# A change to a kernel

A Trainium2 kernel in raw Bass. Each change is traced through the code before it is run; then its result is given, and at the end why.

## The inputs

The reference program's inputs, by name, type and shape:

~~~text
x: float32 [16, 112, 256]
ctx_1024: float32 [16, 375, 256]
mask_BxS2_bf1: bool [16, 375]
mask_1x1xSxS2_ik1: int32 [1, 1, 112, 375]
g_xattn: float32 [4]
g_ffn: float32 [4]
L0_xattn_wq: float32 [256, 256]
L0_xattn_bq: float32 [256]
L0_xattn_wk: float32 [256, 256]
L0_xattn_bk: float32 [256]
L0_xattn_wv: float32 [256, 256]
L0_xattn_bv: float32 [256]
L0_xattn_ln_g: float32 [256]
L0_xattn_ln_b: float32 [256]
L0_xattn_kan_base_w: float32 [256, 256]
L0_xattn_kan_spline_w: float32 [256, 256, 8]
L0_xattn_kan_spline_scaler: float32 [256, 256]
L0_ffn_Wq: float32 [256, 256]
L0_ffn_routers: float32 [255, 256]
L0_ffn_leaf_keys: float32 [256, 256]
L0_ffn_leaf_values: float32 [256, 256]
L0_ffn_Wout_w: float32 [256, 256]
L0_ffn_Wout_b: float32 [256]
L1_xattn_Wq: float32 [1024, 256]
L1_xattn_Wkv: float32 [2048, 256]
L1_xattn_Wout: float32 [256, 1024]
L1_xattn_b_out: float32 [256]
L1_ffn_w1: float32 [8, 256, 128]
L1_ffn_b1: float32 [8, 128]
L1_ffn_w2: float32 [8, 128, 256]
L1_ffn_b2: float32 [8, 256]
L1_ffn_centroids: float32 [8, 256]
L1_ffn_w_route: float32 [8, 256]
L2_xattn_Wq: float32 [256, 256]
L2_xattn_bq: float32 [256]
L2_xattn_Wk: float32 [256, 256]
L2_xattn_bk: float32 [256]
L2_xattn_Wv: float32 [256, 256]
L2_xattn_bv: float32 [256]
L2_xattn_Wo: float32 [256, 256]
L2_xattn_bo: float32 [256]
L2_ffn_ln_w: float32 [256]
L2_ffn_Wg: float32 [256, 8]
L2_ffn_bg: float32 [8]
L2_ffn_W1a: float32 [8, 256, 1024]
L2_ffn_b1a: float32 [8, 1024]
L2_ffn_W1b: float32 [8, 256, 1024]
L2_ffn_b1b: float32 [8, 1024]
L2_ffn_W2: float32 [8, 1024, 256]
L2_ffn_b2: float32 [8, 256]
L3_xattn_Wq: float32 [256, 256]
L3_xattn_bq: float32 [256]
L3_xattn_Wk: float32 [256, 256]
L3_xattn_bk: float32 [256]
L3_xattn_Wv: float32 [256, 256]
L3_xattn_bv: float32 [256]
L3_xattn_Wo: float32 [256, 256]
L3_xattn_bo: float32 [256]
L3_ffn_w1: float32 [8, 704, 256]
L3_ffn_w2: float32 [8, 256, 704]
L3_ffn_w3: float32 [8, 704, 256]
L3_ffn_new_w1: float32 [1, 704, 256]
L3_ffn_new_w2: float32 [1, 256, 704]
L3_ffn_new_w3: float32 [1, 704, 256]
L3_ffn_gate_weight: float32 [8, 256]
L3_ffn_new_gate_weight: float32 [1, 256]
L3_ffn_gate_bias: float32 [1]
~~~

## The kernel

This version passes the check below. Parts that the changes do not touch are left out, as marked.

~~~python
from contextlib import ExitStack
import numpy as np
import concourse.bass as bass
from concourse import mybir
F32 = mybir.dt.float32
U8 = mybir.dt.uint8
I32 = mybir.dt.int32
ALU = mybir.AluOpType
ACT = mybir.ActivationFunctionType
AX = mybir.AxisListType
P = 128
B, S, D, SK = 16, 112, 256, 375
DC = D // P
KC = 3
KT = SK // KC
EPS = 1e-5
# ... lines 17 to 19 left out
        self.sem, self.per = new(name), per
    def at(self, b, k=0):
        return b * self.per + (k + 1)
def has(b, lag):
    return not isinstance(b, int) or b - lag >= 0
def more(b):
    return not isinstance(b, int) or b < B - 1
def exists(b):
    return not isinstance(b, int) or 0 <= b < B
# ... lines 29 to 38 left out
class Core:
# ... lines 40 to 63 left out
    def inverse_root(self, pool, t):
        return pool.tensor_tensor(t[:], t[:], self.minus_half[:].unsqueeze(1).to_broadcast([S, B, 1]), ALU.pow)
# ... lines 66 to 70 left out
        for dst, src, sem in self.requested:
# ... lines 72 to 74 left out
        for sem in self.spent_sems:
            pool.sem_clear(sem)
class Arena:
    def __init__(self, core, name, width):
        self.room, self.used = core.stack.enter_context(core.nc.sbuf_tensor(name, [P, width], F32)), 0
# ... lines 80 to 82 left out
    def take(self, shape):
        rows, *dims = shape
        begin, self.used = self.used, self.used + int(np.prod(dims))
        part = self.room[0:rows, begin:self.used]
        letters = "abc"[:len(dims)]
        if len(dims) == 1:
            return part
        return part.rearrange(f"p ({' '.join(letters)}) -> p {' '.join(letters)}", **dict(zip(letters, dims)))
class Norm:
    def __init__(self, core, sb, sig):
        self.core = core
        self.mv, self.rstd = sb("mv", [S, B, 2]), sb("rstd", [S, B, 1])
        self.s_mv, self.s_var = sig("ln_mv", 1), sig("ln_var", 1)
        self.ready = sig("rstd_ready", 1).sem
    def on_vector(self, dve):
        for b in range(B):
            dve.bn_aggr(self.mv[:, b, :], self.core.row_stats[:, b, :]).then_inc(self.s_mv.sem, 1)
        dve.wait_ge(self.s_mv.sem, B)
        dve.tensor_scalar(self.rstd[:], self.mv[:, :, 1:2], EPS, None, ALU.add).then_inc(self.s_var.sem, 1)
    def on_gpsimd(self, pool):
        pool.wait_ge(self.s_var.sem, 1)
        self.core.inverse_root(pool, self.rstd).then_inc(self.ready, 1)
def sub_names(ctx, nc, stage):
    sb = lambda n, s, d=F32: ctx.enter_context(nc.sbuf_tensor(f"{stage}_{n}", s, d))
    ps = lambda n, s, d=F32: ctx.enter_context(nc.psum_tensor(f"{stage}_{n}", s, d))
    return sb, ps
SKP = SK + 1
def batches(eng, body, lead, tail):
    body(-1, 1)
    for b in range(lead):
        body(b, b % 2)
    with eng.Fori(lead // 2, B // 2 - 1, 1) as j:
        body(j * 2, 0)
        body(j * 2 + 1, 1)
    for b in range(B - 2, B + tail):
# ... lines 118 to 124 stand in the diff
        [[], [("q", 4), ("k", 4)], [("k", 5), ("k", 6)], [("k", 7)]]],
    2: [[[], [("k", 0)], [("kr", 0)], [("xT",)]],
        [[], [("q", 0)], [("out",)], [("qr", 0)]],
        [[], [("v", 0, 0)], [("v", 1, 0)], [("v", 2, 0)]],
        [[], [("k", 1)], [("kr", 1)], [("rt",)]]],
    3: [[[], [("k", 0)], [("v", 0, 0)], [("xT",)]],
        [[], [("out",)], [("q", 0)], []],
        [[], [("v", 1, 0)], [], []],
        [[], [("k", 1)], [("v", 2, 0)], [("rt",)]]],
}
BANKS, TURNS = 3, 3
LAG = {"k": 1, "kr": 1, "v": 1, "xT": 1, "q": 1, "qr": 1, "qtok": 1, "rt": 0, "turn": 0, "out": -1,
       "oback": -1, "lnt": -1, "kan": -2}
KAN_RES, KAN_VAR, KAN_RESN, KAN_LNT, KAN_DIST, KAN_EARLY = 1, 4, 5, 7, (8, 9), 10
KAN_SILU, KAN_CUBE1, KAN_LATE = 0, (1, 2), 3
KAN_TANH, KAN_ABS, KAN_ACTS_EARLY = 0, (1, 2), 3
KAN_NEAR2, KAN_NEAR1, KAN_SQ1, KAN_ACTS_LATE = (0, 1), (2, 4), (3, 5), 6
KAN_SQ2, KAN_CUBE2, KAN_BASES, KAN_POOLS = (0, 2), (1, 3), (4, 5), 6
def attention_stage(core, layer, heads, hd, scale, rope=False, mask=None, kan=False, moe=None):
    nc, dram = core.nc, core.dram
    x_all, ident, gate = core.x_all, core.ident, core.gates[:, layer:layer + 1]
    tag = f"a{layer}"
    DQ = heads * hd
    QC = DQ // P
    name = lambda n: f"L{layer}x_{n}"
    GH = 4
    NG = heads // GH
    WIDE = P // max(hd, 32)
    late = layer != 1
    divided = late and not kan
    cycles = CYCLES[layer]
    lead, tail = (4, 2) if kan else (2, 1)
    ring, places = [], 0
    for i in range(NG):
        for pos in range(TURNS + 1):
            for u in ([("turn", i, pos - 1)] if pos else []) + cycles[i][pos]:
                if u[0] != "rest":
                    ring.append((u, places % BANKS))
                places += 1
    assert places % BANKS == 0
    bank_of = dict(ring)
    jobs = [u for u, _ in ring if LAG[u[0]] == 1]
    index_of = {j: i for i, j in enumerate(jobs)}
    plain = lambda u: u[0] in ("k", "kr", "v", "xT", "qtok") or (u[0] == "q" and layer == 1)
    on_bank = {r: [j for j in jobs if plain(j) and bank_of[j] == r] for r in range(BANKS)}
# ... lines 170 to 174 left out
    OC = heads * hd // P
    o_parts = 2 if hd == 64 else 1
    o_blocks = OC // o_parts
    with ExitStack() as ctx:
# ... lines 179 to 195 left out
        if hd == 16:
            halves = room([P, 2])
            small += [(halves, "halves")]
        if kan:
# ... lines 200 to 216 left out
        for part, signal in ((small, s_small), (weights, s_w)):
            for dst, what in part:
                src = dram[name(what)]
                if what in ("bqrow", "bvrow", "bo"):
                    src = src.to_broadcast([S, D])
# ... lines 222 to 224 left out
        if kan:
# ... lines 226 to 233 left out
        qT = sb("qT", [P, 2, 2 if hd == 16 else 1, QC, S])
        kT = sb("kT", [P, 2, QC, SK])
        VW = max(hd, 32)
        v = sb("v", [KT, 2, KC, heads, VW])
        probs = sb("probs", [S, 2, GH, SKP])
        pT = sb("pT", [KT, 2, GH * KC, S])
        negmax = sb("negmax", [S, heads])
        rowsum = sb("rowsum", [S, 2, heads])
        rinv = sb("rinv", [S, heads])
        oT = sb("oT", [P, OC, S])
        if divided:
            rexp = sb("rexp", [S, heads, hd])
# ... lines 246 to 250 left out
        if hd == 16:
# ... lines 252 to 260 left out
        if kan:
            qtok = sb("qtok", [S, 2, D])
            res = sb("res", [S, D])
            stats2, mv2, rstd2 = sb("stats2", [S, 6]), sb("mv2", [S, 2]), sb("rstd2", [S, 1])
# ... lines 265 to 268 left out
            dist = sb("dist", [P, DC, 8, S])
            near2, near1 = sb("near2", [P, DC, 8, S]), sb("near1", [P, DC, 8, S])
# ... lines 271 to 273 left out
        full_ps = ps("full_ps", [P, BANKS, 512])
# ... lines 275 to 280 left out
        s_scores = sig("scores_ready", heads)
        s_max = sig("max_ready", heads if mask else heads // 2)
        s_probs = sig("probs_ready", heads)
# ... lines 284 to 287 left out
        s_scaled = sig("probs_scaled", heads)
# ... lines 289 to 301 left out
        if hd == 16:
# ... lines 303 to 306 left out
        if kan:
            s_setup = sig("setup", 1)
            s_k1, s_k2 = sig("kan_dve_early", KAN_EARLY), sig("kan_dve_late", KAN_LATE)
            s_ka1, s_ka2 = sig("kan_act_early", KAN_ACTS_EARLY), sig("kan_act_late", KAN_ACTS_LATE)
            s_kp = sig("kan_pool", KAN_POOLS)
            s_pow2 = sig("rstd2_ready", 1)
            s_oback = sig("o_turned", 1)
# ... lines 314 to 316 left out
        def copied(u, b):
            kind = u[0]
            if plain(u):
                r = bank_of[u]
# ... lines 321 to 333 left out
            if kind == "oback":
                return s_k1.sem, s_k1.at(b, KAN_RES - 1)
            if kind == "lnt":
                return s_k1.sem, s_k1.at(b, KAN_LNT)
            return s_x.sem, s_x.at(b)
        def ahead(t, par, i):
            if i + 1 < NG:
                return [(t, par, i + 1)] if exists(t) else []
            return [(t + 1, 1 - par, 0)] if exists(t + 1) else []
# ... lines 343 to 346 left out
        def head(i, a):
            return 8 * (i // 2) + 2 * a + i % 2 if hd == 16 else i * GH + a
        def uses_at(t, i, pos):
            return [u for u in cycles[i][pos] if u[0] != "rest" and exists(t + LAG[u[0]])]
        def v_of(par, t, part):
            if hd == 16:
                pairs = v[:, par, t].rearrange("p h w -> p (h w)").rearrange("p (j a d) -> p j a d", a=4, d=16)
                return pairs[:, :, 0::3, :]
            h = v_width // hd
            return v[:, par, t, part * h:(part + 1) * h, 0:hd]
        def v_job(job_ps):
            if hd == 16:
                return job_ps[0:KT, 0:v_width].rearrange("p (j e d) -> p j e d", e=2, d=16)
            return job_ps[0:KT, 0:v_width].rearrange("p (h d) -> p h d", d=hd)
        def q_of(par, n):
            if hd == 16:
                r = 32 * ((n % 8) // 2)
                return qT[r:r + 32, par, n % 2, n // 8, :], r, 32, n // 8
            at = n * hd
            return qT[at % P:at % P + hd, par, 0, at // P, :], at % P, hd, at // P
        with nc.Block() as block:
            @block.sync
            def _(sp):
                if mask == "scores":
                    sp.dma_start(mask_in[:, 0, :], dram["mask_scores"]).then_inc(s_maskin[0].sem, 16)
                def load(b, par, known):
# ... lines 373 to 376 left out
                    if mask == "keys":
# ... lines 378 to 380 left out
                        sp.dma_start(mask_in[:, par, :], dram["mask_keys"][b].to_broadcast([S, SK])).then_inc(s_maskin[par].sem, 16)
# ... lines 382 to 390 left out
            def _(pool):
# ... lines 392 to 404 left out
                def spread(b):
                    pool.wait_ge(s_rinv.sem, s_rinv.at(b))
                    pool.sem_inc(s_tick[3].sem, 1)
                    pool.tensor_copy(rexp[:], rinv[:].unsqueeze(2).to_broadcast([S, heads, hd])).then_inc(s_rexp.sem, 1)
                def kan_early(b):
                    pool.wait_ge(s_k1.sem, s_k1.at(b, KAN_VAR))
                    pool.tensor_tensor(rstd2[:], rstd2[:], core.minus_half[:], ALU.pow).then_inc(s_pow2.sem, 1)
                def square(b, c):
                    pool.wait_ge(s_ka2.sem, s_ka2.at(b, KAN_NEAR2[c]))
                    pool.sem_inc(s_tick[3].sem, 1)
                    pool.tensor_tensor(sq2[:, c], near2[:, c], near2[:, c], ALU.mult).then_inc(s_kp.sem, 1)
                def cube(b, c):
                    pool.wait_ge(s_kp.sem, s_kp.at(b, KAN_SQ2[c]))
                    pool.sem_inc(s_tick[3].sem, 1)
                    pool.tensor_tensor(near2[:, c], sq2[:, c], near2[:, c], ALU.mult).then_inc(s_kp.sem, 1)
                def add_bases(b, c):
                    pool.wait_ge(s_k2.sem, s_k2.at(b, KAN_CUBE1[c]))
                    pool.wait_ge(s_kp.sem, s_kp.at(b, KAN_CUBE2[c]))
                    if has(b, 1):
                        pool.wait_ge(s_out.sem, s_out.at(b - 1))
                    pool.sem_inc(s_tick[3].sem, 1)
                    pool.tensor_tensor(bases[:, c], near2[:, c], near1[:, c], ALU.add).then_inc(s_kp.sem, 1)
                def kan_body(t, par):
                    if exists(t - 2):
# ... lines 429 to 438 stand in the diff
                def body(t, par):
                    if exists(t + 1):
                        power(t + 1)
                    if rope and exists(t + 1):
                        rope_add(t + 1, 1 - par, 0)
                    if exists(t + 1):
                        if isinstance(t, int) and t == -1:
                            pool.wait_ge(s_bo.sem, 3 if late else 1)
                        add_bias(t + 1)
                    if divided and exists(t):
                        spread(t)
                    if rope and exists(t + 1):
                        rope_add(t + 1, 1 - par, 1)
                if kan:
                    power(0)
                batches(pool, kan_body if kan else body, lead, tail)
            @block.tensor
            def _(pe):
                pe.wait_ge(s_w.sem, 16 * len(weights))
                pe.wait_ge(s_small.sem, 16 * len(small))
                def bank_free(u, t):
                    k = ring.index((u, bank_of[u]))
                    for back in range(1, len(ring) + 1):
                        before, bank = ring[(k - back) % len(ring)]
                        b = t + LAG[before[0]] - (back > k)
                        if bank == bank_of[u] and exists(b):
                            pe.wait_ge(*copied(before, b))
                            break
                def run_use(u, t, par):
                    kind, b = u[0], t + LAG[u[0]]
                    par = par if LAG[kind] % 2 == 0 else 1 - par
                    use_ps = full_ps[:, bank_of[u], :]
# ... lines 471 to 479 left out
                    elif kind == "v":
                        if u == kv[0]:
                            in_ctx(pe, b, par)
                        _, k, part = u
                        for c in range(DC):
                            mm = pe.matmul(use_ps[0:KT, 0:v_width], ctxT[:, par, c, k * KT:(k + 1) * KT],
                                           wv[:, c, part * v_width:(part + 1) * v_width],
# ... lines 487 to 504 left out
                    elif kind == "qtok":
# ... lines 506 to 520 left out
                    elif kind == "oback":
# ... lines 522 to 524 left out
                        mm.then_inc(s_oback.sem, 1)
                    elif kind == "lnt":
                        pe.wait_ge(s_k1.sem, s_k1.at(b, KAN_RESN))
# ... lines 528 to 532 left out
                def kan_output(b, kan_ps):
                    if isinstance(b, int) and b == 0:
                        pe.wait_ge(s_setup.sem, 4 + DC)
                    pe.wait_ge(s_k2.sem, s_k2.at(b, KAN_SILU))
                    for c in range(DC):
                        pe.matmul(kan_ps, silu[:, c, :], base_w[:, c, :], start=(c == 0), stop=False)
                    for c in range(DC):
                        pe.wait_ge(s_kp.sem, s_kp.at(b, KAN_BASES[c]))
# ... lines 541 to 544 left out
                def scores(b, par, i):
# ... lines 546 to 550 left out
                    else:
                        needed = [("k", chunk), ("k", chunk + 1), ("q", chunk // 4 * 4)]
                        last_on = {bank_of[u]: u for u in sorted(needed, key=index_of.get)}
                        for u in last_on.values():
                            pe.wait_ge(*copied(u, b))
                    if i == 0:
                        if hd == 16:
# ... lines 558 to 569 left out
                def turn(b, i, k):
# ... lines 571 to 577 left out
                    for j in used:
                        a, t = divmod(j, KC)
                        mm = pe.transpose(full_ps[0:KT, bank_of["turn", i, k], (j % 4) * S:(j % 4 + 1) * S],
                                          probs[:, i % 2, a, t * KT:(t + 1) * KT], ident[0:S, 0:S])
                    mm.then_inc(s_turned.sem, 1)
                def pv(b, par, i):
# ... lines 584 to 591 left out
                    first, last = (i % 2 == 0, i % 2 == 1) if hd == 16 else (True, True)
                    for a0 in range(0, GH, WIDE):
                        block = i // 2 if hd == 16 else (i * GH + a0) // WIDE % 4
# ... lines 595 to 600 left out
                def body(t, par):
                    for i in range(NG):
                        for group in ahead(t, par, i):
                            scores(*group)
                        for group in behind(t, par, i):
                            pv(*group)
# ... lines 607 to 611 left out
                if hd == 16:
# ... lines 613 to 620 left out
            def _(act):
                act.wait_ge(s_small.sem, 16 * len(small))
                def copy_use(u, t, par):
# ... lines 624 to 627 left out
                    use_ps = full_ps[:, bank_of[u], :]
# ... lines 629 to 641 left out
                    elif kind == "v":
                        _, k, part = u
                        if hd == 16 and isinstance(b, int) and b < 2:
                            act.wait_ge(s_zero.sem, 1)
                        act.activation(v_of(par, k, part), v_job(use_ps), ACT.Copy).then_inc(free, 1)
                    elif kind == "xT":
                        if has(b, 1):
                            act.wait_ge(*job([j for j in jobs if j[0] in ("q", "qr", "qtok")][-1], b - 1))
# ... lines 650 to 655 left out
                    elif hd == 16:
# ... lines 657 to 665 left out
                def exps(b, par, i, which):
                    for a in which:
                        n, m = head(i, a), i * GH + a
                        act.wait_ge(s_max.sem, s_max.at(b, m if mask else m // 2))
                        src = masked[:, i % 2, a, :] if mask else sc_ps[:, a, 0:SK]
                        act.activation(probs[:, i % 2, a, 0:SK], src, ACT.Exp, bias=negmax[:, m:m + 1],
                                       scale=-1.0 if mask else 1.0,
                                       accum_out=rowsum[:, par, n:n + 1]).then_inc(s_probs.sem, 1)
                def copy_turn(b, i):
                    act.wait_ge(s_turned.sem, s_turned.at(b, TURNS * i))
                    act.activation(pT[:, i % 2, 0:4, :], full_ps[0:KT, bank_of["turn", i, 0], 0:4 * S]
                                   .rearrange("p (j s) -> p j s", j=4), ACT.Copy).then_inc(s_pTc[0].sem, 1)
                def copy_o(b, part):
                    act.wait_ge(s_pv.sem, s_pv.at(b, (part + 1) * NG // o_parts - 1))
                    if has(b, 1):
                        used = s_oback if kan else s_out
                        act.wait_ge(used.sem, used.at(b - 1))
                    act.activation(oT[:, part * o_blocks:(part + 1) * o_blocks, :],
                                   o_ps[:, 0:o_blocks * S].rearrange("p (c s) -> p c s", c=o_blocks),
                                   ACT.Copy).then_inc(s_o.sem, 1)
                def near(b, c, dst, reach):
                    act.wait_ge(s_ka1.sem, s_ka1.at(b, KAN_ABS[c]))
                    act.activation(dst[:, c], dist[:, c], ACT.Relu, scale=-1.0, bias=reach).then_inc(s_ka2.sem, 1)
                def near_two(b, c):
                    if has(b, 1):
                        act.wait_ge(s_kp.sem, s_kp.at(b - 1, KAN_BASES[c]))
                    near(b, c, near2, 2.0)
# ... lines 693 to 738 stand in the diff
                        groups = ahead(t, par, i)
                        for group in groups:
                            exps(*group, (0, 1))
                        if exists(t):
                            copy_turn(t, i)
                        for group in groups:
                            exps(*group, (2, 3))
                        if i == 0 and not divided and exists(t - 1):
                            copy_o(t - 1, o_parts - 1)
                        if o_parts == 2 and i == NG // 2 and exists(t):
                            copy_o(t, 0)
                        for pos in range(1, TURNS + 1):
                            copies(t, par, i, pos)
                if kan:
                    act.wait_ge(s_setup.sem, 2)
                batches(act, kan_body if kan else body, lead, tail)
            @block.vector
            def _(dve):
                dve.wait_ge(s_small.sem, 16 * len(small))
                def hold(sem, value):
                    dve.wait_ge(sem, value)
                    dve.sem_inc(s_tick[1].sem, 1)
                if hd == 16:
                    dve.memset(v[:], 0.0).then_inc(s_zero.sem, 1)
                if mask == "scores":
# ... lines 764 to 767 left out
                if kan:
                    dve.tensor_tensor(bqrow[:], bqrow[:], bvrow[:], ALU.add).then_inc(s_setup.sem, 1)
                    dve.tensor_scalar(bqs[:], bq[:], scale, None, ALU.mult).then_inc(s_setup.sem, 1)
                elif divided:
                    dve.tensor_copy(bvb[:], bv[:].unsqueeze(2).to_broadcast([P, OC, S])).then_inc(s_bo.sem, 1)
# ... lines 773 to 780 left out
                def norm_stats(b):
                    dve.bn_stats(stats[:], x_all[:, b, :]).then_inc(s_ln.sem, 1)
                    hold(s_ln.sem, s_ln.at(b, 0))
                    dve.bn_aggr(mv[:], stats[:]).then_inc(s_ln.sem, 1)
                    dve.wait_ge(s_ln.sem, s_ln.at(b, 1))
                    dve.tensor_scalar(rstd[:], mv[:, 1:2], EPS, None, ALU.add).then_inc(s_ln.sem, 1)
# ... lines 787 to 792 left out
                def make_mask(b, par):
                    in_ctx(dve, b, par, s_maskin)
                    if has(b, 2):
                        dve.wait_ge(s_max.sem, s_max.at(b - 2, heads - 1))
                    dve.tensor_scalar(mask_add[:, par, :], mask_in[:, par, :], 1.0, FLT_MAX, ALU.subtract, ALU.mult)\
                        .then_inc(s_mask.sem, 1)
                def copy_use(u, t, par):
                    if on_scalar(u) or u[0] in ("oback", "lnt"):
# ... lines 801 to 803 left out
                    use_ps = full_ps[:, bank_of[u], :]
                    free = copied(u, b)[0]
                    if kind == "out":
                        update(b, use_ps)
                        return
                    if kind == "kan":
# ... lines 810 to 826 left out
                    elif kind == "v":
                        _, k, part = u
                        dve.tensor_copy(v_of(par, k, part), v_job(use_ps)).then_inc(free, 1)
                    else:
                        dve.tensor_tensor(qtok[:, par, :], use_ps[0:S, 0:D], bqrow[:], ALU.add).then_inc(free, 1)
                def halve_q(b, par):
# ... lines 833 to 840 left out
                    if has(b, 2):
                        dve.wait_ge(s_scores.sem, s_scores.at(b - 2, heads - 1))
# ... lines 843 to 845 left out
                def row_max(b, par, i):
                    if mask == "keys" and i == 0:
                        dve.wait_ge(s_mask.sem, s_mask.at(b))
                    for a in range(GH) if mask else range(GH // 2):
                        m = i * GH + a
                        if mask:
                            hold(s_scores.sem, s_scores.at(b, m))
                            bias = mask_add[:, par if mask == "keys" else 0, :]
                            dve.tensor_tensor_reduce(out=masked[:, i % 2, a, :], in0=sc_ps[:, a, 0:SK], in1=bias,
                                                     scale=-1.0, scalar=FLT_MAX, op0=ALU.add, op1=ALU.min,
                                                     accum_out=negmax[:, m:m + 1]).then_inc(s_max.sem, 1)
                        else:
                            m = i * GH + 2 * a
                            dve.wait_ge(s_scores.sem, s_scores.at(b, m + 1))
                            dve.tensor_reduce(negmax[:, m:m + 2], sc_ps[:, 2 * a:2 * a + 2, 0:SK], AX.X, ALU.max,
                                              negate=True).then_inc(s_max.sem, 1)
                def invert(b, par):
                    dve.wait_ge(s_probs.sem, s_probs.at(b, heads - 1))
                    dve.reciprocal(rinv[:], rowsum[:, par, :]).then_inc(s_rinv.sem, 1)
                def scale_probs(b, par, i):
                    m = i * GH
                    dve.wait_ge(s_probs.sem, s_probs.at(b, m + GH - 1))
                    dve.reciprocal(rinv[:, m:m + GH], rowsum[:, par, m:m + GH]).then_inc(s_rinv.sem, 1)
                    hold(s_rinv.sem, s_rinv.at(b, i))
                    for a in range(GH):
                        dve.tensor_scalar(probs[:, i % 2, a, :], probs[:, i % 2, a, :], rinv[:, m + a:m + a + 1], None,
                                          ALU.mult).then_inc(s_scaled.sem, 1)
                def copy_turn(b, i, k):
                    dve.wait_ge(s_turned.sem, s_turned.at(b, TURNS * i + k))
                    dve.tensor_copy(pT[:, i % 2, 4 * k:4 * (k + 1), :], full_ps[0:KT, bank_of["turn", i, k], 0:4 * S]
                                    .rearrange("p (j s) -> p j s", j=4)).then_inc(s_pTc[1].sem, 1)
                def divide_o(b):
                    dve.wait_ge(s_pv.sem, s_pv.at(b, NG - 1))
                    dve.wait_ge(s_rtc.sem, s_rtc.at(b))
                    if has(b, 1):
                        dve.wait_ge(s_out.sem, s_out.at(b - 1))
                    dve.tensor_tensor(oT[:], o_ps[:, 0:OC * S].rearrange("p (c s) -> p c s", c=OC), rt[:], ALU.mult)\
                        .then_inc(s_o.sem, 1)
                def update(b, use_ps):
                    dve.wait_ge(s_out.sem, s_out.at(b))
                    if not kan:
                        dve.wait_ge(s_biased.sem, s_biased.at(b))
                    dve.scalar_tensor_tensor(out=x_all[:, b, :], in0=use_ps[0:S, 0:D], scalar=gate,
                                             in1=x_all[:, b, :], op0=ALU.mult, op1=ALU.add).then_inc(s_x.sem, 1)
# ... lines 890 to 909 stand in the diff
                            .then_inc(s_k1.sem, 1)
                    if part == 2:
                        dve.wait_ge(s_lnt.sem, s_lnt.at(b))
                        ln_ps = full_ps[:, bank_of[("lnt",)], :]
                        for c in range(DC):
                            dve.tensor_scalar(lnT[:, c, :], ln_ps[:, c * S:(c + 1) * S], lng[:, c:c + 1],
                                              lnb[:, c:c + 1], ALU.mult, ALU.add).then_inc(s_k1.sem, 1)
                        dve.wait_ge(s_k1.sem, s_k1.at(b, KAN_LNT))
                        if has(b, 1):
                            dve.wait_ge(s_ka2.sem, s_ka2.at(b - 1, KAN_NEAR1[1]))
                        for c in range(DC):
                            distance(c)
                def distance(c):
                    dve.scalar_tensor_tensor(
                        out=dist[:, c], in0=lnT[:, c, :].unsqueeze(1).to_broadcast([P, 8, S]), scalar=2.5,
                        in1=centers[:].unsqueeze(2).to_broadcast([P, 8, S]),
                        op0=ALU.mult, op1=ALU.subtract).then_inc(s_k1.sem, 1)
                def kan_silu(b):
                    if has(b, 1):
                        dve.wait_ge(s_out.sem, s_out.at(b - 1))
                    dve.wait_ge(s_ka1.sem, s_ka1.at(b, KAN_TANH))
                    dve.scalar_tensor_tensor(out=silu[:], in0=bend[:], scalar=1.0, in1=lnT[:], op0=ALU.add,
                                             op1=ALU.mult).then_inc(s_k2.sem, 1)
                def kan_cube(b, c):
                    dve.wait_ge(s_ka2.sem, s_ka2.at(b, KAN_SQ1[c]))
                    dve.scalar_tensor_tensor(out=near1[:, c], in0=sq1[:, c], scalar=-4.0,
                                             in1=near1[:, c], op0=ALU.mult, op1=ALU.mult).then_inc(s_k2.sem, 1)
                def copies(t, par, i, pos):
                    for u in uses_at(t, i, pos):
                        copy_use(u, t, par)
                def kan_body(t, par):
                    if isinstance(t, int) and t == 0:
# ... lines 942 to 976 stand in the diff
                    if exists(t - 2):
                        row_stats(t - 2)
                def body(t, par):
                    for i in range(NG):
                        groups = ahead(t, par, i)
                        for group in groups:
                            row_max(*group)
                        if i == 0 and divided and exists(t - 1):
                            divide_o(t - 1)
                        if divided and i == NG - 1 and exists(t):
                            invert(t, par)
                        if hd == 16 and i == 2 and exists(t + 1):
                            halve_q(t + 1, 1 - par)
                        if i == 0 and exists(t + 1):
                            if moe and isinstance(t, int) and t + 1 < lead:
                                dve.wait_ge(moe.x_in, 16 * (t + 2))
                            norm_stats(t + 1)
                        copies(t, par, i, 1)
                        if exists(t):
                            copy_turn(t, i, 1)
                        if i == 0 and exists(t + 1):
                            norm_apply(t + 1)
                            if mask == "keys":
                                make_mask(t + 1, 1 - par)
                        copies(t, par, i, 2)
                        if exists(t):
                            copy_turn(t, i, 2)
                        copies(t, par, i, 3)
                        if not late:
                            for group in groups:
                                scale_probs(*group)
                        if i == NG - 1 and exists(t - 1):
                            row_stats(t - 1)
                def kan_setup():
# ... lines 1011 to 1014 left out
                    for c in range(DC):
                        dve.tensor_tensor(spline_w[:, c], spline_w[:, c],
                                          scaler[:, c, :].unsqueeze(1).to_broadcast([P, 8, D]),
                                          ALU.mult).then_inc(s_setup.sem, 1)
                if kan:
                    norm_stats(0)
                    norm_apply(0)
                batches(dve, kan_body if kan else body, lead, tail)
def setup_stage(core):
    nc = core.nc
    core.x_rest_in = core.lasting("x_rest_in")
# ... lines 1026 to 1028 left out
    with nc.Block() as block:
        @block.sync
        def _(sp):
            sp.dma_start(core.gates[:], core.dram["gates"].to_broadcast([S, 8])).then_inc(s_g, 16)
# ... lines 1033 to 1048 left out
def tree_stage(core):
# ... lines 1050 to 1054 left out
    with ExitStack() as ctx:
# ... lines 1056 to 1086 left out
        with nc.Block() as block:
# ... lines 1088 to 1173 left out
            def _(dve):
# ... lines 1175 to 1181 left out
                def tree(g):
# ... lines 1183 to 1185 left out
                    for level in range(LEVELS):
# ... lines 1187 to 1194 left out
                        else:
                            ins = dve.tensor_tensor(below, paths[level - 1][:].unsqueeze(3)
                                                    .to_broadcast([S, 2, n, 2]), here, ALU.mult)
# ... lines 1198 to 1219 left out
class Plan:
# ... lines 1221 to 1225 left out
    def __init__(self, core, ctx, layer, E):
# ... lines 1227 to 1230 left out
        self.part = sb("part", [P, T])
# ... lines 1232 to 1234 left out
def route_stage(core, layer, E, moe):
# ... lines 1236 to 1241 left out
    with ExitStack() as ctx:
# ... lines 1243 to 1249 left out
        else:
# ... lines 1251 to 1256 left out
            loads += [(bg[:], dram[name("gate_bias")]), (number[:], dram[f"numbers{E}"].to_broadcast([S, E])),
                      (below[:], dram["below"]), (limits[:], dram["limits"].to_broadcast([S, LIMITS])),
                      (before[:], dram[f"before{E}"].to_broadcast([S, E * E])),
                      (tile_no[:], dram[f"tile_no{E}"]), (slot_no[:], dram["slot_no"].to_broadcast([S, P])),
                      (first_no[:], dram[f"first_no{E}"].to_broadcast([S, T])),
# ... lines 1262 to 1288 left out
            at, place = sb("at", [S, B, 8], mybir.dt.uint32), sb("place", [S, B, 8])
# ... lines 1290 to 1319 left out
        with nc.Block() as block:
# ... lines 1321 to 1441 left out
            def _(dve):
# ... lines 1443 to 1496 left out
                def done(ins):
                    steps[0] += 1
                    ins.then_inc(s_rt.sem, 1)
                    dve.wait_ge(s_rt.sem, steps[0])
                over_experts = lambda t: t.unsqueeze(2).to_broadcast([S, B, E])
# ... lines 1502 to 1523 left out
                else:
# ... lines 1525 to 1528 left out
                    every = number[:].unsqueeze(1).to_broadcast([S, B, E])
# ... lines 1530 to 1556 left out
                    counts = now[:, 2 * B - 1, :].unsqueeze(2).to_broadcast([S, E, LIMITS])
                    done(dve.tensor_tensor(over[:], counts, limits[:].unsqueeze(1).to_broadcast([S, E, LIMITS]),
                                           ALU.is_gt))
                    done(dve.tensor_reduce(tiles_of[:], over[:], AX.X, ALU.add))
                    done(dve.tensor_tensor(earlier[:], before[:], tiles_of[:].unsqueeze(1).to_broadcast([S, E, E]),
# ... lines 1562 to 1564 left out
                    done(dve.tensor_tensor(passed[:], tile_no[:].unsqueeze(2).to_broadcast([1, T, E]),
                                           ends[0:1].unsqueeze(1).to_broadcast([1, T, E]), ALU.is_ge))
# ... lines 1567 to 1572 left out
                    done(dve.tensor_tensor(new[:], new[:], first[:].unsqueeze(1).to_broadcast([S, 2 * B, E]), ALU.add))
# ... lines 1574 to 1579 left out
                    by_tile = lambda t: t.unsqueeze(2).to_broadcast([S, 2 * B, T])
                    done(dve.tensor_tensor(in_tile[:, :, 0, :], first_no[:].unsqueeze(1).to_broadcast([S, 2 * B, T]),
                                           by_tile(high[:]), ALU.is_equal))
                    for k in range(2):
                        dve.tensor_tensor(in_tile[:, k * B:(k + 1) * B, 1, :], in_tile[:, k * B:(k + 1) * B, 0, :],
                                          token[:].unsqueeze(2).to_broadcast([S, B, T]), ALU.mult)
                    done(dve.tensor_tensor(in_tile[:, :, 2, :], in_tile[:, :, 0, :],
                                           by_tile(share[:].rearrange("s k b -> s (k b)")), ALU.mult))
                    for c in range(0, 2 * B, SPOTS):
                        dve.tensor_tensor(at_slot[:, c:c + SPOTS, :],
                                          slot_no[:].unsqueeze(1).to_broadcast([S, SPOTS, P]),
                                          low[:, c:c + SPOTS].unsqueeze(2).to_broadcast([S, SPOTS, P]),
# ... lines 1592 to 1595 left out
                    dve.tensor_copy(plan.part[:], part_ps)
# ... lines 1597 to 1602 left out
def small_experts_stage(core, moe):
    nc, dram, x_all = core.nc, core.dram, core.x_all
    E = 8
    with ExitStack() as ctx:
# ... lines 1607 to 1621 left out
        with nc.Block() as block:
# ... lines 1623 to 1628 left out
            def groups(eng, body):
# ... lines 1630 to 1633 left out
            def _(pe):
# ... lines 1635 to 1654 left out
                groups(pe, body)
            @block.scalar
            def _(act):
# ... lines 1658 to 1665 left out
                groups(act, body)
            @block.vector
            def _(dve):
# ... lines 1669 to 1678 left out
                groups(dve, body)
    moe.stack.close()
def experts_stage(core, layer, E, F, moe, out=None):
# ... lines 1682 to 1694 left out
    with ExitStack() as ctx:
# ... lines 1696 to 1734 left out
        with nc.Block() as block:
# ... lines 1736 to 1760 left out
            def _(sp):
                if biased:
                    sp.dma_start(ln_w[:], dram[name("ln_w")]).then_inc(s_ln.sem, 16)
                def load(t, par):
# ... lines 1765 to 1775 left out
                    if biased:
                        sp.dma_start(b2[:, par], dram[name("b2")][bass.ds(e, 1), :].to_broadcast([P, D]))\
# ... lines 1778 to 1829 left out
            def _(act):
# ... lines 1831 to 1838 left out
                def body(t, par):
# ... lines 1840 to 1850 left out
                    if biased:
# ... lines 1852 to 1854 left out
                        act.activation(b2_part[:, par, :], b2[:, par, :], ACT.Copy, scale=plan.part[:, bass.ds(t, 1)])\
# ... lines 1856 to 1862 left out
            def _(dve):
                def body(t, par):
# ... lines 1865 to 1879 left out
                    part = plan.part[:, bass.ds(t, 1)]
                    if biased:
                        dve.wait_ge(s_b2.sem, s_b2.at(t))
                        dve.scalar_tensor_tensor(out=y_out[:, par, :], in0=y_ps[:, par, 0:D], scalar=part,
                                                 in1=b2_part[:, par, :], op0=ALU.mult, op1=ALU.add)\
                            .then_inc(s_y.sem, 1)
                    else:
                        dve.tensor_scalar(y_out[:, par, :], y_ps[:, par, 0:D], part, None, ALU.mult)\
# ... lines 1888 to 1893 left out
def flamingo(nc, dram, out):
    with ExitStack() as stack:
        core = Core(nc, dram, stack)
        moe = [None] + [Moe() for _ in range(3)]
        todo = [
            attention_stage(core, 0, heads=8, hd=32, scale=D ** -0.5, kan=True),
            tree_stage(core),
            attention_stage(core, 1, heads=16, hd=64, scale=64 ** -0.5, mask="keys"),
            route_stage(core, 1, 8, moe[1]),
            small_experts_stage(core, moe[1]),
            attention_stage(core, 2, heads=16, hd=16, scale=0.25, rope=True),
            route_stage(core, 2, 8, moe[2]),
            experts_stage(core, 2, 8, 1024, moe[2]),
            attention_stage(core, 3, heads=16, hd=16, scale=0.25, mask="scores", moe=moe[2]),
# ... lines 1908 to 2008 left out
~~~

## The check

Each version is built for the chip and then run in the instruction-level simulator with its race detector on. The run must end, and the outputs must be finite and agree with the reference within bounds. A version can fail by a data race, a semaphore race, a deadlock, NaN or inf, wrong values, a read of memory that it has not written, or a refusal by the build. The simulator fills memory that was never written with NaN and refuses most reads of bytes that still belong to an earlier tile.

## Change 1, to the kernel above

~~~diff
--- before.py
+++ after.py
@@ -118,7 +118,7 @@
         body(b, b % 2)
 CYCLES = {
     0: [[[("xT",)], [("k", 0)], [("q", 0), ("oback",)], [("v", 0, 0), ("k", 1)]],
-        [[], [("lnt",)], [("kan",)], [("v", 1, 0), ("qtok",), ("v", 2, 0), ("rest",)]]],
+        [[], [], [("lnt",), ("kan",)], [("v", 1, 0), ("qtok",), ("v", 2, 0), ("rest",)]]],
     1: [[[], [("v", 0, 0), ("v", 0, 1)], [("v", 1, 0)], [("v", 1, 1)]],
         [[], [("v", 2, 0), ("v", 2, 1)], [("out",)], [("xT",)]],
         [[], [("k", 0), ("q", 0)], [("k", 1), ("k", 2)], [("k", 3)]],
@@ -429,10 +429,11 @@
                         for c in range(DC):
                             square(t - 2, c)
                             cube(t - 2, c)
+                    if exists(t - 2):
+                        add_bases(t - 2, 0)
                     if exists(t - 1):
                         kan_early(t - 1)
                     if exists(t - 2):
-                        add_bases(t - 2, 0)
                         add_bases(t - 2, 1)
                     if exists(t + 2):
                         power(t + 2)
@@ -693,46 +694,48 @@
                 def square(b, c):
                     act.wait_ge(s_ka2.sem, s_ka2.at(b, KAN_NEAR1[c]))
                     act.activation(sq1[:, c], near1[:, c], ACT.Square).then_inc(s_ka2.sem, 1)
-                def kan_early(b):
+                def bend_over(b):
                     act.wait_ge(s_k1.sem, s_k1.at(b, KAN_LNT))
                     act.activation(bend[:], lnT[:], ACT.Tanh, scale=0.5).then_inc(s_ka1.sem, 1)
-                    for c in range(DC):
-                        act.wait_ge(s_k1.sem, s_k1.at(b, KAN_DIST[c]))
-                        act.activation(dist[:, c], dist[:, c], ACT.Abs).then_inc(s_ka1.sem, 1)
+                def absolute(b, c):
+                    act.wait_ge(s_k1.sem, s_k1.at(b, KAN_DIST[c]))
+                    act.activation(dist[:, c], dist[:, c], ACT.Abs).then_inc(s_ka1.sem, 1)
+                def near_one(b, c):
+                    if has(b, 1):
+                        act.wait_ge(s_kp.sem, s_kp.at(b - 1, KAN_BASES[c]))
+                    near(b, c, near1, 1.0)
                 def copies(t, par, i, pos):
                     for u in uses_at(t, i, pos):
                         copy_use(u, t, par)
                 def kan_body(t, par):
                     groups = ahead(t, par, 0)
                     copies(t, par, 0, 0)
-                    if exists(t - 2):
-                        near(t - 2, 0, near1, 1.0)
-                        square(t - 2, 0)
+                    if exists(t):
+                        copy_turn(t, 0)
+                    if exists(t - 1):
+                        copy_o(t - 1, 0)
                     for group in groups:
                         exps(*group, (0, 1))
-                    if exists(t - 1):
-                        copy_o(t - 1, 0)
-                    if exists(t):
-                        copy_turn(t, 0)
+                    copies(t, par, 0, 1)
                     for group in groups:
-                        exps(*group, (2, 3))
-                    copies(t, par, 0, 1)
-                    if exists(t - 2):
-                        near(t - 2, 1, near1, 1.0)
-                        square(t - 2, 1)
+                        exps(*group, (2,))
                     copies(t, par, 0, 2)
+                    for group in groups:
+                        exps(*group, (3,))
                     copies(t, par, 0, 3)
                     groups = ahead(t, par, 1)
-                    for group in groups:
-                        exps(*group, (0, 1))
                     if exists(t):
                         copy_turn(t, 1)
                     for group in groups:
-                        exps(*group, (2, 3))
+                        exps(*group, (0, 1, 2, 3))
                     if exists(t - 1):
-                        kan_early(t - 1)
-                        near_two(t - 1, 0)
-                        near_two(t - 1, 1)
+                        bend_over(t - 1)
+                        for c in range(DC):
+                            absolute(t - 1, c)
+                            near_two(t - 1, c)
+                        for c in range(DC):
+                            near_one(t - 1, c)
+                            square(t - 1, c)
                     copies(t, par, 1, 3)
                 def body(t, par):
                     for i in range(NG):
@@ -890,20 +893,21 @@
                 def row_stats(b):
                     hold(s_x.sem, s_x.at(b))
                     dve.bn_stats(core.row_stats[:, b, :], x_all[:, b, :]).then_inc(s_stats.sem, 1)
-                def kan_early(b, par, part):
+                def kan_residual(b):
+                    dve.wait_ge(s_oback.sem, s_oback.at(b))
+                    back_ps = full_ps[0:S, bank_of[("oback",)], 0:D].rearrange("s (h d) -> s h d", d=hd)
+                    dve.tensor_tensor(res[:].rearrange("s (h d) -> s h d", d=hd), back_ps,
+                                      rinv[:].unsqueeze(2).to_broadcast([S, heads, hd]), ALU.mult).then_inc(s_k1.sem, 1)
+                def kan_variance(b, par):
                     def done(ins, k):
                         ins.then_inc(s_k1.sem, 1)
                         hold(s_k1.sem, s_k1.at(b, k))
-                    if part == 0:
-                        dve.wait_ge(s_oback.sem, s_oback.at(b))
-                        back_ps = full_ps[0:S, bank_of[("oback",)], 0:D].rearrange("s (h d) -> s h d", d=hd)
-                        dve.tensor_tensor(res[:].rearrange("s (h d) -> s h d", d=hd), back_ps,
-                                          rinv[:].unsqueeze(2).to_broadcast([S, heads, hd]), ALU.mult).then_inc(s_k1.sem, 1)
-                        dve.wait_ge(s_k1.sem, s_k1.at(b, 0))
-                        done(dve.tensor_tensor(res[:], res[:], qtok[:, par, :], ALU.add), KAN_RES)
-                        done(dve.bn_stats(stats2[:], res[:]), KAN_RES + 1)
-                        done(dve.bn_aggr(mv2[:], stats2[:]), KAN_RES + 2)
-                        dve.tensor_scalar(rstd2[:], mv2[:, 1:2], EPS, None, ALU.add).then_inc(s_k1.sem, 1)
+                    dve.wait_ge(s_k1.sem, s_k1.at(b, 0))
+                    done(dve.tensor_tensor(res[:], res[:], qtok[:, par, :], ALU.add), KAN_RES)
+                    done(dve.bn_stats(stats2[:], res[:]), KAN_RES + 1)
+                    done(dve.bn_aggr(mv2[:], stats2[:]), KAN_RES + 2)
+                    dve.tensor_scalar(rstd2[:], mv2[:, 1:2], EPS, None, ALU.add).then_inc(s_k1.sem, 1)
+                def kan_early(b, par, part):
                     if part == 1:
                         dve.wait_ge(s_pow2.sem, s_pow2.at(b))
                         dve.tensor_scalar(resn[:], res[:], mv2[:, 0:1], rstd2[:, 0:1], ALU.subtract, ALU.mult)\
@@ -942,35 +946,37 @@
                         kan_setup()
                     for group in ahead(t, par, 0):
                         row_max(*group)
+                    if exists(t - 2):
+                        kan_cube(t - 2, 0)
                     if exists(t):
                         copy_turn(t, 0, 1)
-                    if exists(t - 2):
-                        kan_silu(t - 2)
                     if exists(t - 1):
-                        kan_early(t - 1, 1 - par, 0)
+                        kan_residual(t - 1)
                     if exists(t):
                         copy_turn(t, 0, 2)
+                    if exists(t - 1):
+                        kan_variance(t - 1, 1 - par)
                     if exists(t - 2):
-                        kan_cube(t - 2, 0)
+                        kan_cube(t - 2, 1)
+                        kan_silu(t - 2)
+                    for group in ahead(t, par, 1):
+                        row_max(*group)
                     if exists(t - 1):
                         kan_early(t - 1, 1 - par, 1)
-                    for group in ahead(t, par, 1):
-                        row_max(*group)
-                    if exists(t - 2):
-                        kan_cube(t - 2, 1)
                     if exists(t):
                         copy_turn(t, 1, 1)
-                        invert(t, par)
                     if exists(t - 1):
                         kan_early(t - 1, 1 - par, 2)
+                    if exists(t):
+                        invert(t, par)
                     if exists(t + 2):
                         if isinstance(t, int) and t == -1:
                             dve.wait_ge(core.x_rest_in.sem, 16)
                         norm_stats(t + 2)
+                    if exists(t - 2):
+                        update(t - 2, full_ps[:, bank_of[("kan",)], :])
                     if exists(t):
                         copy_turn(t, 1, 2)
-                    if exists(t - 2):
-                        update(t - 2, full_ps[:, bank_of[("kan",)], :])
                     if exists(t + 2):
                         norm_apply(t + 2)
                     copies(t, par, 1, 3)
~~~

### Trace

**1. The diff, hunk by hunk.**
- `CYCLES[0]`: `("lnt",)` moves from i=1 pos 1 to pos 2, before `("kan",)`. This touches `ring`, `bank_of` and the PE order.
- Pool `kan_body`: `add_bases(t-2, 0)` moves before `kan_early(t-1)`. It touches `s_kp`, `s_pow2`, `s_k2`, `bases` and `near1`.
- ACT: `kan_early` is split into `bend_over` and `absolute`. `near_one` gains a wait on `s_kp`, and near1/sq1 for t-1 are now made at the end of body t. The exps are split and `copy_turn`/`copy_o` move earlier. It touches `s_ka1`, `s_ka2`, `near1`, `sq1`, `dist`.
- DVE helpers: part 0 of `kan_early` is split into `kan_residual` and `kan_variance` (`s_k1`, `res`, `stats2`, `mv2`, `rstd2`).
- DVE `kan_body`: new order of cubes, silu, row_max, residual, invert, update and turn copies (`s_k2`, `silu`, `near1`, `rinv`, `oT` consumers, banks).

**2. Banks.** Counting places: xT 0, turn00 1, k0 2, turn01 3, q0 4, oback 5, turn02 6, v0 7, k1 8, turn10 9. Before the change lnt was 10 (bank 1) and turn11 was 11 (bank 2). Now turn11 is 10 (bank 1), lnt 11 (bank 2), kan 12 (bank 0), turn12 13 (bank 1), v1 14, qtok 15, v2 16, rest 17. The total is 18, so `assert places % BANKS == 0` holds. `bank_free` derives its waits from `ring`: lnt waits for k1's copy, turn12 for turn11's, v1 for lnt's (`s_k1.at(b, KAN_LNT)`). The readers take banks by name, so every reuse is still guarded.

**3. `s_ka1` and `s_ka2` counts.** Each batch now issues Tanh, Abs 0, Abs 1 on `s_ka1`: indices 0, 1, 2, equal to `KAN_TANH, KAN_ABS = 0, (1, 2)`. On `s_ka2` the order is near2[0], near2[1], near1[0], sq1[0], near1[1], sq1[1]: 0 to 5, equal to `KAN_NEAR2 = (0, 1)`, `KAN_NEAR1 = (2, 4)`, `KAN_SQ1 = (3, 5)`. They agree.

**4. `s_k1` and `s_kp` counts.** Residual 0, sum 1, bn_stats 2, bn_aggr 3, variance add 4, resn 5, lnT 6 and 7, dist 8 and 9, total 10 = `KAN_EARLY`. On Pool: square 0, cube 1, square 2, cube 3, add 4, add 5. `kan_early` in between increments only `s_pow2`. Both sequences match.

**5. `s_k2` counts.** The increments are one in `kan_silu` and one per `kan_cube`. The old order in a body was silu, cube 0, cube 1, which fits `KAN_SILU, KAN_CUBE1, KAN_LATE = 0, (1, 2), 3`. The new body runs `kan_cube(t - 2, 0)`, then later `kan_cube(t - 2, 1)` and `kan_silu(t - 2)`. For batch b the values become 3b+1 for cube 0, 3b+2 for cube 1, 3b+3 for silu. No hunk changes the constants line; the hunk headers go from 118 to 429 with no offset, so it stands as before.
The waits that use it are:
- Pool `add_bases(b, c)`: `s_k2.at(b, KAN_CUBE1[c])` is 3b+2 for c=0 and 3b+3 for c=1. Each value now comes after the cube it needs, merely later than necessary.
- PE `kan_output`: `pe.wait_ge(s_k2.sem, s_k2.at(b, KAN_SILU))` is 3b+1, now met by cube 0, two DVE instructions before silu is written.

The question is whether anything else orders the silu write before `pe.matmul(kan_ps, silu[:, c, :], ...)`.

**6. Middle trips.** In body t=2, PE runs `lnt` for batch 1 just before `kan` for batch 0. That lnt waits on `s_k1.at(1, KAN_RESN)`, and DVE issues resn(1) (`kan_early` part 1) after silu(0). If a later DVE completion is taken to cover earlier ones, the read is ordered here by accident. The same cover exists for t=2 to 16, where batch t-1 exists.

**7. Last trip.** `batches` with tail 2 ends with t in 14..17. At t=17, b=15 for kan (LAG -2), while lnt would be batch 16: `exists(16)` is false, so `uses_at` drops it. The turns of batch 17 are absent too. On PE, `bank_free(("kan",), 17)` walks back on bank 0: turn10, turn02, turn01, xT and the previous qtok do not exist, and the previous kan is batch 14, giving a wait on `s_x.at(14)`, an update done in body 16. The next wait is `s_k2 >= 46`. Nothing else stands before the matmuls on silu; `s_kp.at(15, KAN_BASES[c])` comes only after them.
On DVE in body 17: no row_max, then cube(15,0) raises `s_k2` to 46, then cube(15,1), then silu(15) raises it to 48. The remaining waits are `s_ka2.at(15, KAN_SQ1[1])`, already met in ACT's body 16, and silu's own. So PE may read silu at 46 while DVE is still in cube(15,1), a pass over 8·112 = 896 elements per partition, before overwriting silu. The Trainium skill's architecture page says engines run in parallel and synchronise only through semaphores. No semaphore orders this DVE write with this PE read, and PE would also take batch 14's silu values.

**8. near1, sq1 and dist reuse.** `near_one(t-1, c)` waits for `s_kp.at(t-2, KAN_BASES[c])`; that add waited for cube c (step 5), so both near1 and sq1 of t-2 are free. `distance(c)` waits for `s_ka2.at(b - 1, KAN_NEAR1[1])`, after which dist has no readers. Closed.

**9. Deadlock.** PE's k1 (bank 2 after oback) needs `kan_residual`, which DVE issues after only row_max, cube(t-2,0) and copy_turn(t,0,1); all three depend on earlier PE work or ACT's previous body. `copy_turn(t,1,2)` now follows `update(t-2)`, which needs PE's kan at pos 2, before turn12 at pos 3. That kan needs Pool's add 1, after `kan_early(t-1)` waiting on the variance, which DVE issues earlier. ACT's `near_one` waits on the same Pool adds. No cycle appears in the printed lines; the PE pos loop (607 to 611) is left out.

**10. rinv and qtok.** `invert(t)` still follows `kan_residual(t-1)` on DVE, behind `kan_variance`'s wait for `s_k1.at(b, 0)`, and `qtok` is rewritten only by the later `copies(t, par, 1, 3)`, behind the hold on `s_k1` after its read. Closed.

**11. Weighing.** One fault remains: the `KAN_SILU` wait now names cube 0's increment, and at t=17 no other wait covers the read of `silu`. It occurs on every schedule, because the ordering is missing however the timing falls. The wait's values still come from one engine in order, so it is not a semaphore race. The race detector should report an unordered write and read of `silu` before any output is compared; without it, the stale batch 14 values would be wrong values. The forecast is a data race.

Verdict before the run: it fails with a data race (chance of passing: 4 in 100).

### Result

The version failed with a data race.

~~~text
RaceCondition: Single-core race (core 0)
READ(a0_silu) without proper synchronization with prior op WRITE(a0_silu) which is DVE instruction #470, but this READ is only synchronized with DVE instructions through #468.
Prior Instruction I-2965 : DVE TensorScalarPtr wait:S[a0_kan_act_early]>=46 out=[dt.float32@a0_silu_set:[[224, 128], [1, 224]]] in=[dt.float32@a0_bend_set:[[224, 128], [1, 224]], 1, dt.float32@a0_lnT_set:[[224, 128], [1, 224]]] op0=AluOpType.add reverse0=False op1=AluOpType.mult reverse1=False apply_transpose=False is_tensor_scalar_addr=False is_scalar_tensor_tensor=True is_tensor_tensor_scan=False negate_second_output=False  update:S[a0_kan_dve_late]++1
Current Instruction I-1646 :  PE Matmult wait:S[a0_kan_dve_late]>=46 out=[dt.float32@a0_full_ps_set:[[1536, 112], [1, 256]]] in=[dt.float32@attention_room_set+1546:[[10204, 128], [1, 256]], dt.float32@a0_silu_set:[[224, 128], [1, 112]]] start_tensor_calc=True stop_tensor_calc=False tile_size=(128, 128) tile_position=(0, 0) 
~~~

## Trying a fix

Step 7 found it: the PE `Matmult` waits for `a0_kan_dve_late` >= 46, which cube 0 supplies as DVE #468; #470 is the write of `a0_silu`. The constants must name the new order. Renumbering them cures the PE wait and both `add_bases` waits while keeping the cubes first.

~~~diff
--- before.py
+++ after.py
@@ -137,5 +137,5 @@
        "oback": -1, "lnt": -1, "kan": -2}
 KAN_RES, KAN_VAR, KAN_RESN, KAN_LNT, KAN_DIST, KAN_EARLY = 1, 4, 5, 7, (8, 9), 10
-KAN_SILU, KAN_CUBE1, KAN_LATE = 0, (1, 2), 3
+KAN_SILU, KAN_CUBE1, KAN_LATE = 2, (0, 1), 3
 KAN_TANH, KAN_ABS, KAN_ACTS_EARLY = 0, (1, 2), 3
 KAN_NEAR2, KAN_NEAR1, KAN_SQ1, KAN_ACTS_LATE = (0, 1), (2, 4), (3, 5), 6
~~~

For batch 15 PE now waits for 48, the increment of silu itself, and Pool waits for 46 and 47, each the cube it reads. The total stays 3. No new cycle should arise: `add_bases(b, 1)` already waited for 3b+3, and the same group on PE needs that add. `near_one` still follows the cube through `s_kp`. What remains is a fault behind the first one, in left-out lines or in the output comparison, which looks unlikely. Chance of passing: 92 in 100.

The patched version passed the check.

The run confirms the renumbering: the check passes, `lnt` move and later silu included. The patch cures the fault by making the PE wait count silu's own increment. It keeps the new order and gives up no part of the change. The two `add_bases` waits were safe but late, and the same line makes them exact; no run tested that part alone, and the patched version was not run on a chip.

## Why change 1 failed

A wait on a counted semaphore whose increments sit on one engine's compute instructions covers that engine's compute instructions up to the increment that brings it to the awaited value, and none after it; this follows from `at` and the race report. Before the change `kan_silu` ran before both cubes in its body, so index 0 was its own increment. A chip would be exposed too: the Trainium skill's architecture page says engines run in parallel and synchronise only through semaphores, so PE could read batch 14's or half-written `silu`.

The trace in hindsight. Step 5 found the cause and step 7 decided it. Steps 2, 3 and 4 hold on a recount: 18 places in the ring, divisible by 3, the bank list, and the `s_ka2`, `s_k1` and `s_kp` indices. One phrase of step 5 is too broad: cube 0 comes two DVE instructions before silu only at t=17, while in the middle trips the turn copies, the residual and the variance can also stand between them. The count of two holds for the increments of `s_k2`, so the conclusion stands.

Step 6 left open whether a later DVE wait covers silu. The report names a value that belongs to batch 15, not an earlier batch's, which supports that it does. Step 9 rested partly on the left-out PE position loop, and the first run ended in a race, so it alone did not settle the absence of deadlock. The patched version, with the same instruction order and other `s_k2` wait values, passed, which shows no deadlock in the simulator for that version.

To carry over. When instructions that increment one counted semaphore are reordered, recompute every index constant that names one of them, and test the last trip, where a neighbouring wait that covers the gap may no longer be issued.
